# A change to a kernel

A Trainium2 kernel in Tile for eight cores. Each change is traced through the code before it is run; then its result is given, and at the end why.

## The inputs

From the reference program:

~~~python
kernel_name = 'mk_macaron_d1_jaxref_r2_a0cfcf'
_drawn_inputs = setup_float32
def setup_float32(seed: int=0):
    np.random.seed(seed)
    _w = jnp.asarray
    def _L0_attn_setup():
        import jax, jax.numpy as jnp
        import numpy as np
        import math
        B, T, E = (1, 1024, 512)
        H = 16
        D = E // H
        L = 64
        key = jax.random.key(0)
        ks = jax.random.split(key, 7)
        s = lambda fan: 1.0 / math.sqrt(fan)
        return {'hidden_states': jax.random.normal(ks[0], (B, T, E), dtype=jnp.float32), 'Wq': jax.random.normal(ks[1], (E, E), dtype=jnp.float32) * s(E), 'Wk_down': jax.random.normal(ks[2], (L, E), dtype=jnp.float32) * s(E), 'Wv_down': jax.random.normal(ks[3], (L, E), dtype=jnp.float32) * s(E), 'q_to_latent': jax.random.normal(ks[4], (H, D, L), dtype=jnp.float32) * s(D), 'v_up': jax.random.normal(ks[5], (H, L, D), dtype=jnp.float32) * s(L), 'Wout': jax.random.normal(ks[6], (E, E), dtype=jnp.float32) * s(E)}
    _L0_attn_in = _L0_attn_setup()
    def _L0_ffn_setup():
        import jax, jax.numpy as jnp
        import numpy as np
        CAPACITY_RATIO = 0.75
        key = jax.random.key(0)
        k1, k2, k3 = jax.random.split(key, 3)
        B, L, D = (4, 4096, 512)
        x = jax.random.normal(k1, (B, L, D), dtype=jnp.float32)
        w_router = jax.random.normal(k2, (D,), dtype=jnp.float32) * 0.02
        w_block = jax.random.normal(k3, (D, D), dtype=jnp.float32) * 0.02
        return {'x': x, 'w_router': w_router, 'w_block': w_block}
    _L0_ffn_in = _L0_ffn_setup()
    _d = {'L0_attn_hidden_states': _L0_attn_in['hidden_states'], 'L0_attn_Wq': _L0_attn_in['Wq'], 'L0_attn_Wk_down': _L0_attn_in['Wk_down'], 'L0_attn_Wv_down': _L0_attn_in['Wv_down'], 'L0_attn_q_to_latent': _L0_attn_in['q_to_latent'], 'L0_attn_v_up': _L0_attn_in['v_up'], 'L0_attn_Wout': _L0_attn_in['Wout'], 'L0_ffn_w_router': _L0_ffn_in['w_router'], 'L0_ffn_w_block': _L0_ffn_in['w_block']}
    _x0 = _d['L0_attn_hidden_states']
    _d['L0_attn_hidden_states'] = jax.random.normal(jax.random.fold_in(jax.random.key(0), 1), (8, 1024, 512), dtype=_x0.dtype)
    del _x0
    return _d
def setup_float32(seed=0):
    import zlib
    import numpy as np
    out = dict(_drawn_inputs(seed))
    spreads = {}
    factors = {}
    for name, (base, spread) in spreads.items():
        noise = np.random.default_rng([zlib.crc32(name.encode()), seed]).standard_normal(out[name].shape)
        drawn = base * np.exp(spread * noise) if base else spread * noise
        out[name] = jnp.asarray(drawn.astype(out[name].dtype))
    for name, factor in factors.items():
        out[name] = (out[name] * factor).astype(out[name].dtype)
    return out
def setup_inputs():
    return {k: jnp.asarray(v).astype(jnp.bfloat16) for k, v in setup_float32(0).items()}
~~~

## The kernel

This version passes the check below. Lines that stand in the diff are not repeated here, as marked.

~~~python
from concourse import bass, mybir
from concourse.libnrt import PhysicalAddress, get_dma_mask_from_physical, logical_to_physical_core_id
F = mybir.dt.float32
B = mybir.dt.bfloat16
AF = mybir.ActivationFunctionType
ALU = mybir.AluOpType
AX = mybir.AxisListType
PSUM = bass.MemoryType.PSUM
T, E, H, D, L = 1024, 512, 16, 32, 64
NT, KT_, NCH, CW = 8, 4, 4, 256
KSEL = 768
EPS = 1e-5
def input_shard_spec():
    return {"L0_attn_hidden_states": (("core_a", "core_b", "hbm"), None, None)}
def kernel(tc, ins, outs):
    nc = tc.nc
    V, S, G, PE, SP = nc.vector, nc.scalar, nc.gpsimd, nc.tensor, nc.sync
# ... lines 18 to 35 stand in the diff
        q2l = su.tile([128, 4, L], B, name="q2l")
# ... lines 37 to 62 stand in the diff
        q2lT = cst.tile([64, 512], B, name="q2lT")
        woT = cst.tile([128, 4, E], B, name="woT")
# ... lines 65 to 75 stand in the diff
                if h == 0:
# ... lines 77 to 351 stand in the diff
                root = arm.logical - rank
                dst = logical_to_physical_core_id(root, arm.node_id_4)
                pa = PhysicalAddress.from_phys(dst, node_id=arm.node_id_4)
                if rank != 0:
                    mask = get_dma_mask_from_physical(arm.pa.phys, dst)
                    for c in range(NCH):
                        cc.remote_dma(every[c][:, rank, :, :].rearrange("p a d -> p (a d)"), mine[c][:].rearrange("p a d -> p (a d)"),
                                      remote_sem=cc.sems[c], pid=pa.pnc, routing_id=pa.rid, dma_engine_mask=mask)
                else:
                    cc.wait_entry_barrier(synchronizes=[e[:] for e in every])
                    n = sum(bin(get_dma_mask_from_physical(logical_to_physical_core_id(root + r, arm.node_id_4), dst)).count("1") for r in range(1, 8))
                    for c in range(NCH):
                        SP.dma_start(out=out[0, c * 256:(c + 1) * 256, :].rearrange("(a p) d -> p a d", p=128), in_=mine[c][:])
                    for c in range(NCH):
                        cc.wait_inc(cc.sems[c], n, acquire=[every[c][:]])
                        for r in range(1, 8):
                            SP.dma_start(out=out[r, c * 256:(c + 1) * 256, :].rearrange("(a p) d -> p a d", p=128), in_=every[c][:, r, :, :])
        tl_cm.__exit__(None, None, None)
~~~

## The check

Each version is built for the chip and then run in the instruction-level simulator with its race detector on. The run must end, and the outputs must be finite and agree with the reference within bounds. A version can fail by a data race, a semaphore race, a deadlock, NaN or inf, wrong values, a read of memory that it has not written, or a refusal by the build. The simulator fills memory that was never written with NaN and refuses most reads of bytes that still belong to an earlier tile. Tile gives a tile its slot at its first write; tiles of one tag take their slots in the order in which the code first writes them, while other ready work may be reordered; a deadlock over slots is found when the kernel is built.

## Change 1, to the kernel above

~~~diff
--- before.py
+++ after.py
@@ -18,18 +18,25 @@
     x_d = ins["L0_attn_hidden_states"]
     out = outs[0]
     pid = nc.partition_id()
-    with tc.tile_pool(name="cst", bufs=1) as cst:
-        su_cm = tc.tile_pool(name="su", bufs=1)
+    with tc.tile_pool(name="cst", bufs=1) as cst, tc.tile_pool(name="wk", bufs=2, reuse_waits="tile") as wk:
+        psM_cm = tc.tile_pool(name="psM", bufs=1, space=PSUM, reuse_waits="tile")
+        psM = psM_cm.__enter__()
+        psS_cm = tc.tile_pool(name="psS", bufs=5, space=PSUM, reuse_waits="tile")
+        ps = psS_cm.__enter__()
+        su_cm = tc.tile_pool(name="su", bufs=1, reuse_waits="tile")
         su = su_cm.__enter__()
         x_sb = [su.tile([128, 2, E], B, name=f"x{i}") for i in range(4)]
         for i in range(4):
             SP.dma_start(out=x_sb[i][:], in_=x_d[0, i * 256:(i + 1) * 256, :].rearrange("(a p) d -> p a d", p=128))
-        wcol = cst.tile([128, KT_], B, name="wcol")
-        S.dma_start(out=wcol[:], in_=ins["L0_ffn_w_router"][:].rearrange("(k p) -> p k", p=128))
-        wbc = cst.tile([128, E], B, name="wbc")
-        S.dma_start(out=wbc[:], in_=ins["L0_ffn_w_router"][:].unsqueeze(0).to_broadcast([128, E]))
         wb = su.tile([128, KT_, E], B, name="wb")
-        S.dma_start(out=wb[:], in_=ins["L0_ffn_w_block"][:, :].rearrange("(k p) e -> p k e", p=128))
+        SP.dma_start(out=wb[:], in_=ins["L0_ffn_w_block"][:, :].rearrange("(k p) e -> p k e", p=128))
+        wq = su.tile([128, 4, E], B, name="wq")
+        SP.dma_start(out=wq[:], in_=ins["L0_attn_Wq"][:, :].rearrange("(a p) e -> p a e", p=128))
+        wo = su.tile([128, 4, E], B, name="wo")
+        SP.dma_start(out=wo[:], in_=ins["L0_attn_Wout"][:, :].rearrange("(a p) e -> p a e", p=128))
+        wcol = cst.tile([128, KT_, 2], B, name="wcol")
+        S.dma_start(out=wcol[:, :, 0], in_=ins["L0_ffn_w_router"][:].rearrange("(k p) -> p k", p=128))
+        G.memset(wcol[:, :, 1], 1.0)
         wl = su.tile([128, E], B, name="wl")
         S.dma_start(out=wl[0:64, :], in_=ins["L0_attn_Wk_down"][:, :])
         S.dma_start(out=wl[64:128, :], in_=ins["L0_attn_Wv_down"][:, :])
@@ -37,26 +44,20 @@
         S.dma_start(out=q2l[:], in_=ins["L0_attn_q_to_latent"][:, :, :].rearrange("h d l -> (h d) l").rearrange("(a p) l -> p a l", p=128))
         vup = cst.tile([128, H, D], B, name="vup")
         S.dma_start(out=vup[64:128, :, :], in_=ins["L0_attn_v_up"][:, :, :].rearrange("h l d -> l h d"))
-        wq = su.tile([128, 4, E], B, name="wq")
-        SP.dma_start(out=wq[:], in_=ins["L0_attn_Wq"][:, :].rearrange("(a p) e -> p a e", p=128))
-        wo = su.tile([128, 4, E], B, name="wo")
-        SP.dma_start(out=wo[:], in_=ins["L0_attn_Wout"][:, :].rearrange("(a p) e -> p a e", p=128))
+        ones = cst.tile([128, 128], B, name="ones")
+        V.memset(ones[:], 1.0)
         ident = cst.tile([128, 128], B, name="ident")
-        G.memset(ident[:], 0.0)
-        G.affine_select(out=ident[:], in_=ident[:], compare_op=ALU.not_equal, fill=1.0, base=0, pattern=[[-1, 128]], channel_multiplier=1)
+        G.affine_select(out=ident[:], in_=ones[:], compare_op=ALU.is_equal, fill=0.0, base=0, pattern=[[-1, 128]], channel_multiplier=1)
         identf = cst.tile([128, 128], F, name="identf")
         G.tensor_copy(out=identf[:], in_=ident[:])
-        ones = cst.tile([128, 128], B, name="ones")
-        G.memset(ones[:], 1.0)
         onem = cst.tile([128, 128], B, name="onem")
-        G.memset(onem[:], 1.0 / E)
+        V.memset(onem[:], 1.0 / E)
         ut = cst.tile([128, 128], B, name="ut")
-        G.memset(ut[:], 1.0)
-        G.affine_select(out=ut[:], in_=ut[:], compare_op=ALU.is_gt, fill=0.0, base=0, pattern=[[1, 128]], channel_multiplier=-1)
-        epst = cst.tile([128, 1], F, name="epst")
-        G.memset(epst[:], EPS)
+        G.affine_select(out=ut[:], in_=ones[:], compare_op=ALU.is_gt, fill=0.0, base=0, pattern=[[1, 128]], channel_multiplier=-1)
         mhalf = cst.tile([128, 8], F, name="mhalf")
-        G.memset(mhalf[:], -0.5)
+        V.memset(mhalf[:], -0.5)
+        dum = cst.tile([128, 1], F, name="dum")
+        S.activation(out=dum[:], in_=mhalf[:, 0:1], func=AF.Gelu_apprx_tanh)
         wc = cst.tile([128, KT_, E], B, name="wc")
         wqT = cst.tile([128, KT_, E], B, name="wqT")
         wlT = cst.tile([128, KT_, 128], B, name="wlT")
@@ -65,11 +66,18 @@
         x1 = [cst.tile([128, E], F, name=f"x1_{i}") for i in range(NT)]
         s1 = cst.tile([128, NT], F, name="s1")
         s2 = cst.tile([128, NT], F, name="s2")
-        def topk(ps, wk, s_col, tag):
-            cnt = ps.tile([128, NT], F, name=f"cnt{tag}", tag="s")
-            srow = wk.tile([128, T], F, name=f"srow{tag}", tag="srow", bufs=1)
+        Kc = [cst.tile([128, 4, CW], B, name=f"K{c}") for c in range(NCH)]
+        Qc = [cst.tile([128, 4, CW], B, name=f"Q{c}") for c in range(NCH)]
+        Vt = [cst.tile([128, H, 33], B, name=f"V{i}") for i in range(NT)]
+        for i in range(NT):
+            G.memset(Vt[i][:, :, 32:33], 1.0)
+        yu = [cst.tile([128, 2, E], F, name=f"yu{c}") for c in range(NCH)]
+        dl = [cst.tile([128, 2, E], B, name=f"dl{c}") for c in range(NCH)]
+        recs = cst.tile([128, NCH, 4, 2, 4], F, name="recs")
+        def broadcast_scores(pool, wkp, s_col, tag):
+            srow = wkp.tile([128, T], F, name=f"srow{tag}", tag="srow", bufs=1)
             for h in range(2):
-                rp = ps.tile([128, 512], F, name=f"rowp{tag}{h}", tag="s")
+                rp = pool.tile([128, 512], F, name=f"rowp{tag}{h}", tag="s")
                 for i in range(4):
                     ii = h * 4 + i
                     PE.matmul(rp[:, i * 128:(i + 1) * 128], lhsT=s_col[:, ii:ii + 1].to_broadcast([128, 128]), rhs=identf[:], start=True, stop=True)
@@ -77,275 +85,314 @@
                     V.tensor_copy(out=srow[:, :512], in_=rp[:])
                 else:
                     S.copy(out=srow[:, 512:], in_=rp[:])
-            eq = wk.tile([128, NT, 128], B, name=f"eq{tag}", tag="eq", bufs=1)
-            V.tensor_tensor(out=eq[:], in0=srow[:].rearrange("p (i c) -> p i c", c=128), in1=s_col[:].unsqueeze(2).to_broadcast([128, NT, 128]), op=ALU.is_equal)
-            V.tensor_tensor(out=eq[:], in0=eq[:], in1=ut[:].unsqueeze(1).to_broadcast([128, NT, 128]), op=ALU.mult)
-            gs = []
+            eq = wkp.tile([128, NT, 128], B, name=f"eq{tag}", tag="eq", bufs=1)
+            for i in range(NT):
+                V.tensor_scalar(out=eq[:, i, :], in0=srow[:, i * 128:(i + 1) * 128], scalar1=s_col[:, i:i + 1], scalar2=None, op0=ALU.is_equal)
+            G.affine_select(out=eq[:], in_=eq[:], compare_op=ALU.is_gt, fill=0.0, base=0, pattern=[[0, NT], [1, 128]], channel_multiplier=-1)
+            return srow, eq
+        def rank_cols(pool, ptag, wkp, s_col, srow, eq, c, tag):
+            g = wkp.tile([128, NT, CW], B, name=f"G{tag}{c}", tag="G", bufs=4)
+            o = c * CW
             for J in range(NT):
-                g = wk.tile([128, T], B, name=f"G{tag}{J}", tag="G", bufs=8)
-                e = (J + 1) * 128
-                V.tensor_scalar(out=g[:, :e], in0=srow[:, :e], scalar1=s_col[:, J:J + 1], scalar2=None, op0=ALU.is_lt)
-                if e < T:
-                    V.tensor_scalar(out=g[:, e:], in0=srow[:, e:], scalar1=s_col[:, J:J + 1], scalar2=None, op0=ALU.is_le)
-                gs.append(g)
-            for i in range(NT):
+                w = min(max((J + 1) * 128 - o, 0), CW)
+                if w > 0:
+                    V.tensor_scalar(out=g[:, J, :w], in0=srow[:, o:o + w], scalar1=s_col[:, J:J + 1], scalar2=None, op0=ALU.is_lt)
+                if w < CW:
+                    V.tensor_scalar(out=g[:, J, w:], in0=srow[:, o + w:o + CW], scalar1=s_col[:, J:J + 1], scalar2=None, op0=ALU.is_le)
+            cnt = pool.tile([128, 2], F, name=f"cnt{tag}{c}", tag=ptag, **({"bufs": 2} if ptag == "ms" else {}))
+            for a in range(2):
                 for J in range(NT):
-                    PE.matmul(cnt[:, i:i + 1], lhsT=gs[J][:, i * 128:(i + 1) * 128], rhs=ones[:, 0:1], start=(J == 0), stop=False)
-                PE.matmul(cnt[:, i:i + 1], lhsT=eq[:, i, :], rhs=ones[:, 0:1], start=False, stop=True)
+                    PE.matmul(cnt[:, a:a + 1], lhsT=g[:, J, a * 128:(a + 1) * 128], rhs=ones[:, 0:1], start=(J == 0), stop=False)
+                PE.matmul(cnt[:, a:a + 1], lhsT=eq[:, 2 * c + a, :], rhs=ones[:, 0:1], start=False, stop=True)
             return cnt
-        with tc.tile_pool(name="psS", bufs=8, space=PSUM) as ps:
-            cm = ps.tile([128, E], F, name="cm", tag="s")
+        def stats(tiles, tag):
+            mvv = wk.tile([128, 2, 2], F, name=f"mv{tag}", tag="mv")
+            for j in range(2):
+                st = wk.tile([128, 6], F, name=f"st{tag}_{j}", tag="st", bufs=4)
+                V.bn_stats(out=st[:], in_=tiles[j])
+                V.bn_aggr(out=mvv[:, j, :], in_=st[:])
+            ve = wk.tile([128, 2], F, name=f"ve{tag}", tag="ve")
+            V.tensor_scalar(out=ve[:], in0=mvv[:, :, 1], scalar1=EPS, scalar2=None, op0=ALU.add)
+            rs = wk.tile([128, 2], F, name=f"rs{tag}", tag="rs")
+            G.tensor_tensor(out=rs[:], in0=ve[:], in1=mhalf[:, 0:2], op=ALU.pow)
+            return mvv, rs
+        def transposed(src, tag):
+            tp = psM.tile([128, 2, KT_, 128], B, name=f"tp{tag}", tag="ms", bufs=2)
+            for a in range(2):
+                for k in range(KT_):
+                    PE.transpose(tp[:, a, k, :], src[:, a, k * 128:(k + 1) * 128], ident[:])
+            t = wk.tile([128, KT_, 2, 128], B, name=f"xt{tag}", tag="xt")
+            V.tensor_copy(out=t[:].rearrange("p k a c -> p a k c"), in_=tp[:])
+            return t
+        def qkv(c):
+            mv_, rs = stats([x1[2 * c + j][:] for j in range(2)], f"l{c}")
+            xa = wk.tile([128, 2, E], B, name=f"xa{c}", tag="xa", bufs=2)
+            for j in range(2):
+                V.tensor_scalar(out=xa[:, j, :], in0=x1[2 * c + j][:], scalar1=mv_[:, j, 0:1], scalar2=rs[:, j:j + 1], op0=ALU.subtract, op1=ALU.mult)
+            yield
+            xt = transposed(xa, f"a{c}")
+            yield
+            lp = psM.tile([128, CW], F, name=f"lp{c}", tag="ms", bufs=2)
             for k in range(KT_):
-                PE.matmul(cm[:], lhsT=onem[:], rhs=wb[:, k, :], start=(k == 0), stop=(k == KT_ - 1))
-            V.tensor_tensor(out=wc[:], in0=wb[:], in1=cm[:].unsqueeze(1).to_broadcast([128, KT_, E]), op=ALU.subtract)
-            mv = cst.tile([128, NT, 2], F, name="mv1")
-            scp = ps.tile([128, NT], F, name="scp", tag="s")
-            xT = []
-            for i2 in range(4):
-                tp = ps.tile([128, 2, KT_, 128], B, name=f"xtp{i2}", tag="s")
+                PE.matmul(lp[:], lhsT=wlT[:, k, :], rhs=xt[:, k, :, :].rearrange("p a b -> p (a b)"), start=(k == 0), stop=(k == KT_ - 1))
+            lat = wk.tile([128, CW], B, name=f"lat{c}", tag="lat")
+            V.tensor_copy(out=lat[:], in_=lp[:])
+            yield
+            for hq in range(2):
+                qp = psM.tile([128, 2, CW], F, name=f"qp{c}{hq}", tag="ms", bufs=2)
                 for a in range(2):
+                    q = hq * 2 + a
                     for k in range(KT_):
-                        PE.transpose(tp[:, a, k, :], x_sb[i2][:, a, k * 128:(k + 1) * 128], ident[:])
-                t = su.tile([128, 2, KT_, 128], B, name=f"xT{i2}")
-                S.copy(out=t[:], in_=tp[:])
-                xT.append(t)
+                        PE.matmul(qp[:, a, :], lhsT=wqT[:, k, q * 128:(q + 1) * 128], rhs=xt[:, k, :, :].rearrange("p a b -> p (a b)"), start=(k == 0), stop=(k == KT_ - 1))
+                V.tensor_copy(out=Qc[c][:, 2 * hq:2 * hq + 2, :], in_=qp[:])
+                yield
+                kp = psM.tile([128, 2, CW], F, name=f"kp{c}{hq}", tag="ms", bufs=2)
                 for a in range(2):
-                    i = i2 * 2 + a
+                    q = hq * 2 + a
+                    PE.matmul(kp[:, a, :], lhsT=q2lT[:, q * 128:(q + 1) * 128], rhs=lat[0:64, :], start=True, stop=True)
+                V.tensor_copy(out=Kc[c][:, 2 * hq:2 * hq + 2, :], in_=kp[:])
+                yield
+            for j in range(2):
+                vp = psM.tile([128, E], F, name=f"vp{c}{j}", tag="ms", bufs=2)
+                PE.matmul(vp[:], lhsT=lat[64:128, j * 128:(j + 1) * 128], rhs=vup[64:128, :, :].rearrange("p h d -> p (h d)"), start=True, stop=True)
+                V.tensor_copy(out=Vt[2 * c + j][:, :, 0:32], in_=vp[:].rearrange("p (h d) -> p h d", d=32))
+                yield
+        def run(gen):
+            for _ in gen:
+                pass
+        wu = ps.tile([128, 512], F, name="wu", tag="s")
+        for r in range(24):
+            PE.matmul(wu[:, 0:128], lhsT=ones[:], rhs=ones[:], start=True, stop=True)
+        mv = cst.tile([128, NT, 2], F, name="mv1")
+        ssq = cst.tile([128, NT], F, name="ssq")
+        scp = psM.tile([128, NT, 2], F, name="scp", tag="cx")
+        xT = []
+        for i2 in range(4):
+            tp = ps.tile([128, 2, KT_, 128], B, name=f"xtp{i2}", tag="s")
+            for a in range(2):
+                for k in range(KT_):
+                    PE.transpose(tp[:, a, k, :], x_sb[i2][:, a, k * 128:(k + 1) * 128], ident[:])
+            t = su.tile([128, 2, KT_, 128], B, name=f"xT{i2}")
+            S.copy(out=t[:], in_=tp[:])
+            xT.append(t)
+            for a in range(2):
+                i = i2 * 2 + a
+                if i2 < 2:
                     st = su.tile([128, 6], F, name=f"st1_{i}", tag="st", bufs=4)
                     V.bn_stats(out=st[:], in_=x_sb[i2][:, a, :])
                     V.bn_aggr(out=mv[:, i, :], in_=st[:])
-                    for k in range(KT_):
-                        PE.matmul(scp[:, i:i + 1], lhsT=t[:, a, k, :], rhs=wcol[:, k:k + 1], start=(k == 0), stop=(k == KT_ - 1))
-            sumw = cst.tile([128, 1], F, name="sumw")
-            V.reduce_sum(out=sumw[:], in_=wbc[:], axis=AX.X)
-            rstd1 = cst.tile([128, NT], F, name="rstd1")
-            S.activation(out=rstd1[:], in_=mv[:, :, 1], func=AF.Sqrt, bias=epst[:, 0:1])
-            V.reciprocal(out=rstd1[:], in_=rstd1[:])
-            tmp = su.tile([128, NT], F, name="tmp1", tag="tmp")
-            V.tensor_scalar(out=tmp[:], in0=mv[:, :, 0], scalar1=sumw[:, 0:1], scalar2=None, op0=ALU.mult)
-            V.tensor_tensor(out=tmp[:], in0=scp[:], in1=tmp[:], op=ALU.subtract)
-            V.tensor_tensor(out=s1[:], in0=tmp[:], in1=rstd1[:], op=ALU.mult)
-            cnt = topk(ps, su, s1, "a")
-            a1 = cst.tile([128, NT], F, name="a1")
-            c1 = cst.tile([128, NT], F, name="c1")
-            c0 = cst.tile([128, NT], F, name="c0")
+                else:
+                    jk = su.tile([128, E], B, name=f"jk{i}", tag="jk", bufs=2)
+                    S.activation(out=jk[:], in_=x_sb[i2][:, a, :], func=AF.Square, accum_out=ssq[:, i:i + 1])
+                for k in range(KT_):
+                    PE.matmul(scp[:, i, :], lhsT=t[:, a, k, :], rhs=wcol[:, k, :], start=(k == 0), stop=(k == KT_ - 1))
+        swp = psM.tile([128, 1], F, name="swp", tag="ms", bufs=2)
+        for k in range(KT_):
+            PE.matmul(swp[:], lhsT=wcol[:, k, 0:1].to_broadcast([128, 128]), rhs=ones[:, 0:1], start=(k == 0), stop=(k == KT_ - 1))
+        sumw = cst.tile([128, 1], F, name="sumw")
+        V.tensor_copy(out=sumw[:], in_=swp[:])
+        cm = ps.tile([128, E], F, name="cm", tag="s")
+        for k in range(KT_):
+            PE.matmul(cm[:], lhsT=onem[:], rhs=wb[:, k, :], start=(k == 0), stop=(k == KT_ - 1))
+        cms = su.tile([128, E], B, name="cms")
+        S.copy(out=cms[:], in_=cm[:])
+        for k in range(KT_):
+            (G if k < 2 else V).tensor_tensor(out=wc[:, k, :], in0=wb[:, k, :], in1=cms[:], op=ALU.subtract)
+        tmp = su.tile([128, NT], F, name="tmp1", tag="tmp")
+        rstd1 = cst.tile([128, NT], F, name="rstd1")
+        ve1 = su.tile([128, NT], F, name="ve1")
+        V.tensor_scalar(out=ve1[:, 0:4], in0=mv[:, 0:4, 1], scalar1=EPS, scalar2=None, op0=ALU.add)
+        G.tensor_tensor(out=rstd1[:, 0:4], in0=ve1[:, 0:4], in1=mhalf[:, 0:4], op=ALU.pow)
+        V.tensor_scalar(out=mv[:, 4:8, 0], in0=scp[:, 4:8, 1], scalar1=1.0 / E, scalar2=None, op0=ALU.mult)
+        V.tensor_tensor(out=mv[:, 4:8, 1], in0=mv[:, 4:8, 0], in1=mv[:, 4:8, 0], op=ALU.mult)
+        V.scalar_tensor_tensor(out=ve1[:, 4:8], in0=ssq[:, 4:8], scalar=1.0 / E, in1=mv[:, 4:8, 1], op0=ALU.mult, op1=ALU.subtract)
+        V.tensor_scalar(out=ve1[:, 4:8], in0=ve1[:, 4:8], scalar1=0.0, scalar2=EPS, op0=ALU.max, op1=ALU.add)
+        G.tensor_tensor(out=rstd1[:, 4:8], in0=ve1[:, 4:8], in1=mhalf[:, 4:8], op=ALU.pow)
+        V.tensor_scalar(out=tmp[:], in0=mv[:, :, 0], scalar1=sumw[:, 0:1], scalar2=None, op0=ALU.mult)
+        V.tensor_tensor(out=tmp[:], in0=scp[:, :, 0], in1=tmp[:], op=ALU.subtract)
+        V.tensor_tensor(out=s1[:], in0=tmp[:], in1=rstd1[:], op=ALU.mult)
+        srow, eq = broadcast_scores(ps, su, s1, "a")
+        gel = {}
+        def ffn1_gelu(i):
+            hp = ps.tile([128, E], F, name=f"h1_{i}", tag="s")
+            for k in range(KT_):
+                PE.matmul(hp[:], lhsT=xT[i // 2][:, i % 2, k, :], rhs=wc[:, k, :], start=(k == 0), stop=(k == KT_ - 1))
+            g = su.tile([128, E], B, name=f"g1_{i}", tag="g1", bufs=8)
+            S.activation(out=g[:], in_=hp[:], func=AF.Gelu_apprx_tanh, scale=rstd1[:, i:i + 1])
+            gel[i] = g
+        def ffn1_out(c):
+            sl = slice(2 * c, 2 * c + 2)
+            cnt = rank_cols(ps, "s", su, s1, srow, eq, c, "a")
+            a1 = su.tile([128, 2], F, name=f"a1{c}")
+            c1 = su.tile([128, 2], F, name=f"c1{c}")
+            c0 = su.tile([128, 2], F, name=f"c0{c}")
             V.tensor_scalar(out=a1[:], in0=cnt[:], scalar1=KSEL - 0.5, scalar2=0.5, op0=ALU.is_lt, op1=ALU.mult)
-            V.tensor_scalar(out=c1[:], in0=a1[:], scalar1=-1.0, scalar2=0.5, op0=ALU.mult, op1=ALU.add)
-            V.tensor_tensor(out=c1[:], in0=c1[:], in1=rstd1[:], op=ALU.mult)
-            V.tensor_tensor(out=c0[:], in0=c1[:], in1=mv[:, :, 0], op=ALU.mult)
-            V.tensor_scalar(out=c0[:], in0=c0[:], scalar1=-1.0, scalar2=None, op0=ALU.mult)
-            V.tensor_scalar(out=c1[:], in0=c1[:], scalar1=1.0, scalar2=None, op0=ALU.add)
-            for i in range(NT):
-                hp = ps.tile([128, E], F, name=f"h1_{i}", tag="s")
+            V.scalar_tensor_tensor(out=c1[:], in0=a1[:], scalar=0.5, in1=rstd1[:, sl], op0=ALU.subtract, op1=ALU.mult)
+            V.tensor_tensor(out=c0[:], in0=c1[:], in1=mv[:, sl, 0], op=ALU.mult)
+            V.tensor_scalar(out=c1[:], in0=c1[:], scalar1=-1.0, scalar2=1.0, op0=ALU.mult, op1=ALU.add)
+            for a in range(2):
+                i = 2 * c + a
+                y = su.tile([128, E], F, name=f"y1_{i}", tag="y1", bufs=2)
+                G.tensor_scalar(out=y[:], in0=x_sb[c][:, a, :], scalar1=c1[:, a:a + 1], scalar2=c0[:, a:a + 1], op0=ALU.mult, op1=ALU.add)
+                V.scalar_tensor_tensor(out=x1[i][:], in0=gel[i][:], scalar=a1[:, a:a + 1], in1=y[:], op0=ALU.mult, op1=ALU.add)
+        ffn1_gelu(0)
+        ffn1_gelu(1)
+        def wtrans(dst, srcs, parts=128):
+            tq = ps.tile([parts, E], B, name="tw", tag="s")
+            for a in range(4):
+                PE.transpose(tq[:, a * 128:(a + 1) * 128], srcs[a], ident[:])
+            S.copy(out=dst, in_=tq[:])
+        wtrans(wlT[:].rearrange("p a b -> p (a b)"), [wl[:, k * 128:(k + 1) * 128] for k in range(4)])
+        wtrans(q2lT[:], [q2l[:, a, :] for a in range(4)], 64)
+        for k in range(KT_):
+            wtrans(wqT[:, k, :], [wq[:, a, k * 128:(k + 1) * 128] for a in range(4)])
+        ffn1_out(0)
+        run(qkv(0))
+        for i in range(2, NT):
+            ffn1_gelu(i)
+        for c in range(1, 4):
+            ffn1_out(c)
+        for q in range(4):
+            wtrans(woT[:, q, :], [wo[:, a, q * 128:(q + 1) * 128] for a in range(4)])
+        su_cm.__exit__(None, None, None)
+        psS_cm.__exit__(None, None, None)
+        psL_cm = tc.tile_pool(name="psL", bufs=1, space=PSUM, reuse_waits="tile")
+        psL = psL_cm.__enter__()
+        ctxn = {}
+        slots = [0]
+        def attention(c):
+            units = []
+            for q in range(4):
+                full = [(q, sp, j) for sp in range(c) for j in range(4)]
+                diag = [(q, c, j) for j in range(4)]
+                units += (full + diag) if q % 2 == 0 else (diag + full)
+            groups, i = [], 0
+            while i < len(units):
+                cap = 3 if slots[0] % 2 == 0 else 2
+                slots[0] += 1
+                g = [units[i]]
+                i += 1
+                while i < len(units) and len(g) < cap and (units[i][1] == c) == (g[0][1] == c):
+                    g.append(units[i])
+                    i += 1
+                groups.append((g, cap))
+            left = {q: 4 * (c + 1) for q in range(4)}
+            cxt = {}
+            cn = wk.tile([128, 2, E], B, name=f"cn{c}", tag="cn", bufs=2)
+            ctxn[c] = cn
+            def logits(g, cap):
+                diag = g[0][1] == c
+                w = 384 if diag else 512
+                lg = psL.tile([128, cap, 512], F, name=f"lg{c}", tag=f"lg{cap}", bufs=1)
+                for b in range(2):
+                    for u, (q, sp, j) in enumerate(g):
+                        n = 128 if (diag and b) else CW
+                        PE.matmul(lg[:, u, b * CW:b * CW + n], lhsT=Kc[sp][32 * j:32 * j + 32, q, b * 128:(b + 1) * 128],
+                                  rhs=Qc[c][32 * j:32 * j + 32, q, CW - n:CW], start=True, stop=True)
+                p = wk.tile([128, cap, 512], B, name=f"p{c}", tag=f"p{cap}", bufs=3)
+                n = len(g)
+                S.activation(out=p[:, :n, :w], in_=lg[:, :n, :w], func=AF.Exp, scale=0.125)
+                if diag:
+                    v = p[:, :n, :].rearrange("p n (b w) -> p n b w", w=256)[:, :, :, 0:128]
+                    G.affine_select(out=v, in_=v, pattern=[[0, n], [0, 2], [1, 128]], compare_op=ALU.is_ge, fill=0.0, base=0, channel_multiplier=-1)
+                return p
+            def av(g, p):
+                diag = g[0][1] == c
+                for b in range(2):
+                    for u, (q, sp, j) in enumerate(g):
+                        for tt in range(2):
+                            if diag and b and not tt:
+                                continue
+                            first = q not in cxt
+                            if first:
+                                cxt[q] = psM.tile([128, 2, 4, 33], F, name=f"cx{c}_{q}", tag="cx", bufs=1)
+                            o = b * CW + (0 if (diag and b) else tt * 128)
+                            PE.matmul(cxt[q][:, tt, j, :], lhsT=p[:, u, o:o + 128], rhs=Vt[2 * sp + b][:, 4 * q + j, :],
+                                      start=first, stop=True, skip_group_check=True)
+                for (q, sp, j) in g:
+                    left[q] -= 1
+                    if left[q] == 0:
+                        V.reciprocal(out=recs[:, c, q, :, :], in_=cxt[q][:, :, :, 32])
+                        V.tensor_tensor(out=cn[:, :, q * 128:(q + 1) * 128].rearrange("p a (j d) -> p a j d", d=32), in0=cxt[q][:, :, :, 0:32],
+                                        in1=recs[:, c, q, :, :].unsqueeze(3).to_broadcast([128, 2, 4, 32]), op=ALU.mult)
+            pend = []
+            for g, cap in groups:
+                pend.append((g, logits(g, cap)))
+                yield len(groups)
+                if len(pend) > 2:
+                    av(*pend.pop(0))
+            for pp in pend:
+                av(*pp)
+        def post(c):
+            ct = transposed(ctxn[c], f"c{c}")
+            yield
+            x2 = wk.tile([128, 2, E], F, name=f"x2_{c}", tag="x2", bufs=2)
+            for j in range(2):
+                op = psM.tile([128, E], F, name=f"op{c}{j}", tag="ms", bufs=2)
+                for q in range(4):
+                    PE.matmul(op[:], lhsT=ct[:, q, j, :], rhs=woT[:, q, :], start=(q == 0), stop=(q == 3))
+                V.tensor_tensor(out=x2[:, j, :], in0=op[:], in1=x1[2 * c + j][:], op=ALU.add)
+                yield
+            mv_, rs = stats([x2[:, j, :] for j in range(2)], f"f{c}")
+            yield
+            rh = wk.tile([128, 2], F, name=f"rh{c}", tag="rh")
+            V.tensor_scalar(out=rh[:], in0=rs[:], scalar1=0.5, scalar2=None, op0=ALU.mult)
+            xn = wk.tile([128, 2, E], B, name=f"xn{c}", tag="xn", bufs=2)
+            for j in range(2):
+                V.tensor_scalar(out=xn[:, j, :], in0=x2[:, j, :], scalar1=mv_[:, j, 0:1], scalar2=rh[:, j:j + 1], op0=ALU.subtract, op1=ALU.mult)
+            yield
+            G.tensor_tensor(out=yu[c][:], in0=x2[:], in1=xn[:], op=ALU.add)
+            xt = transposed(xn, f"b{c}")
+            yield
+            sp_ = psM.tile([128, 2, 2], F, name=f"sp{c}", tag="ms", bufs=2)
+            for j in range(2):
                 for k in range(KT_):
-                    PE.matmul(hp[:], lhsT=xT[i // 2][:, i % 2, k, :], rhs=wc[:, k, :], start=(k == 0), stop=(k == KT_ - 1))
-                g = su.tile([128, E], B, name=f"g1_{i}", tag="g1", bufs=8)
-                S.activation(out=g[:], in_=hp[:], func=AF.Gelu_apprx_tanh, scale=rstd1[:, i:i + 1])
-                y = su.tile([128, E], F, name=f"y1_{i}", tag="y1", bufs=2)
-                G.tensor_scalar(out=y[:], in0=x_sb[i // 2][:, i % 2, :], scalar1=c1[:, i:i + 1], scalar2=c0[:, i:i + 1], op0=ALU.mult, op1=ALU.add)
-                V.scalar_tensor_tensor(out=x1[i][:], in0=g[:], scalar=a1[:, i:i + 1], in1=y[:], op0=ALU.mult, op1=ALU.add)
-            for k in range(KT_):
-                tq = ps.tile([128, E], B, name=f"tq{k}", tag="s")
-                for a in range(4):
-                    PE.transpose(tq[:, a * 128:(a + 1) * 128], wq[:, a, k * 128:(k + 1) * 128], ident[:])
-                S.copy(out=wqT[:, k, :], in_=tq[:])
-            tl = ps.tile([128, E], B, name="tl", tag="s")
-            for k in range(KT_):
-                PE.transpose(tl[:, k * 128:(k + 1) * 128], wl[:, k * 128:(k + 1) * 128], ident[:])
-            S.copy(out=wlT[:].rearrange("p a b -> p (a b)"), in_=tl[:])
-            tz = ps.tile([64, 512], B, name="tz", tag="s")
-            for a in range(4):
-                PE.transpose(tz[:, a * 128:(a + 1) * 128], q2l[:, a, :], ident[:])
-            S.copy(out=q2lT[:], in_=tz[:])
-            for q in range(4):
-                to = ps.tile([128, E], B, name=f"to{q}", tag="s")
-                for a in range(4):
-                    PE.transpose(to[:, a * 128:(a + 1) * 128], wo[:, a, q * 128:(q + 1) * 128], ident[:])
-                S.copy(out=woT[:, q, :], in_=to[:])
-        su_cm.__exit__(None, None, None)
-        Kc = [cst.tile([128, 4, CW], B, name=f"K{c}") for c in range(NCH)]
-        Vt = [cst.tile([128, H, D], B, name=f"V{i}") for i in range(NT)]
-        yu = [cst.tile([128, E], F, name=f"yu{i}") for i in range(NT)]
-        dl = [cst.tile([128, E], B, name=f"dl{i}") for i in range(NT)]
-        Qc = {}
-        with tc.tile_pool(name="wk", bufs=2, reuse_waits="tile") as wk, tc.tile_pool(name="psL", bufs=1, space=PSUM, reuse_waits="tile") as psL, tc.tile_pool(name="psM", bufs=1, space=PSUM, reuse_waits="tile") as psM:
-            def ln(dst, src, mean_rstd, j):
-                V.tensor_scalar(out=dst, in0=src, scalar1=mean_rstd[0][:, j, 0:1], scalar2=mean_rstd[1][:, j:j + 1], op0=ALU.subtract, op1=ALU.mult)
-            def stats(tiles, tag):
-                mvv = wk.tile([128, 2, 2], F, name=f"mv{tag}", tag="mv")
-                for j in range(2):
-                    st = wk.tile([128, 6], F, name=f"st{tag}_{j}", tag="st", bufs=4)
-                    V.bn_stats(out=st[:], in_=tiles[j][:])
-                    V.bn_aggr(out=mvv[:, j, :], in_=st[:])
-                ve = wk.tile([128, 2], F, name=f"ve{tag}", tag="ve")
-                V.tensor_scalar(out=ve[:], in0=mvv[:, :, 1], scalar1=EPS, scalar2=None, op0=ALU.add)
-                rs = wk.tile([128, 2], F, name=f"rs{tag}", tag="rs")
-                G.tensor_tensor(out=rs[:], in0=ve[:], in1=mhalf[:, 0:2], op=ALU.pow)
-                return mvv, rs
-            def transposed(tiles, tag):
-                tp = psM.tile([128, 2, KT_, 128], B, name=f"tp{tag}", tag="ms", bufs=2)
-                for a in range(2):
-                    for k in range(KT_):
-                        PE.transpose(tp[:, a, k, :], tiles[a][:, k * 128:(k + 1) * 128], ident[:])
-                t = wk.tile([128, KT_, 2, 128], B, name=f"xt{tag}", tag="xt")
-                V.tensor_copy(out=t[:].rearrange("p k a c -> p a k c"), in_=tp[:])
-                return t
-            def qkv(c):
-                mr = stats(x1[2 * c:2 * c + 2], f"l{c}")
-                xa = []
-                for j in range(2):
-                    t = wk.tile([128, E], B, name=f"xa{c}_{j}", tag="xa", bufs=4)
-                    ln(t[:], x1[2 * c + j][:], mr, j)
-                    xa.append(t)
-                xt = transposed(xa, f"a{c}")
-                lp = psM.tile([128, CW], F, name=f"lp{c}", tag="ms", bufs=2)
+                    PE.matmul(sp_[:, j, :], lhsT=xt[:, k, j, :], rhs=wcol[:, k, :], start=(k == 0), stop=(k == KT_ - 1))
+            V.tensor_copy(out=s2[:, 2 * c:2 * c + 2], in_=sp_[:, :, 0])
+            yield
+            hq = wk.tile([128, 2, E], B, name=f"hq{c}", tag="hq")
+            for j in range(2):
+                hp = psM.tile([128, E], F, name=f"h2_{c}{j}", tag="ms", bufs=2)
                 for k in range(KT_):
-                    PE.matmul(lp[:], lhsT=wlT[:, k, :], rhs=xt[:, k, :, :].rearrange("p a b -> p (a b)"), start=(k == 0), stop=(k == KT_ - 1))
-                lat = wk.tile([128, CW], B, name=f"lat{c}", tag="lat")
-                V.tensor_copy(out=lat[:], in_=lp[:])
-                for hq in range(2):
-                    kp = psM.tile([128, 2, CW], F, name=f"kp{c}{hq}", tag="ms", bufs=2)
-                    for a in range(2):
-                        q = hq * 2 + a
-                        PE.matmul(kp[:, a, :], lhsT=q2lT[:, q * 128:(q + 1) * 128], rhs=lat[0:64, :], start=True, stop=True)
-                    V.tensor_copy(out=Kc[c][:, 2 * hq:2 * hq + 2, :], in_=kp[:])
-                qt = wk.tile([128, 4, CW], B, name=f"Q{c}", tag="Q")
-                Qc[c] = qt
-                for hq in range(2):
-                    qp = psM.tile([128, 2, CW], F, name=f"qp{c}{hq}", tag="ms", bufs=2)
-                    for a in range(2):
-                        q = hq * 2 + a
-                        for k in range(KT_):
-                            PE.matmul(qp[:, a, :], lhsT=wqT[:, k, q * 128:(q + 1) * 128], rhs=xt[:, k, :, :].rearrange("p a b -> p (a b)"), start=(k == 0), stop=(k == KT_ - 1))
-                    V.tensor_copy(out=qt[:, 2 * hq:2 * hq + 2, :], in_=qp[:])
-                for j in range(2):
-                    vp = psM.tile([128, E], F, name=f"vp{c}{j}", tag="ms", bufs=2)
-                    PE.matmul(vp[:], lhsT=lat[64:128, j * 128:(j + 1) * 128], rhs=vup[64:128, :, :].rearrange("p h d -> p (h d)"), start=True, stop=True)
-                    V.tensor_copy(out=Vt[2 * c + j][:].rearrange("p h d -> p (h d)"), in_=vp[:])
-            def attention(c):
-                units = []
-                for q in range(4):
-                    full = [(q, sp, j) for sp in range(c) for j in range(4)]
-                    diag = [(q, c, j) for j in range(4)]
-                    units += (full + diag) if q % 2 == 0 else (diag + full)
-                groups, cap, i = [], 3, 0
-                while i < len(units):
-                    g = [units[i]]
-                    i += 1
-                    while i < len(units) and len(g) < cap and (units[i][1] == c) == (g[0][1] == c):
-                        g.append(units[i])
-                        i += 1
-                    groups.append((g, cap))
-                    cap = 5 - cap
-                left = {q: 4 * (c + 1) for q in range(4)}
-                started = set()
-                cxt = {}
-                ctxn = [wk.tile([128, CW], B, name=f"cn{c}_{q}", tag="cn", bufs=8) for q in range(4)]
-                def logits(g, cap):
-                    diag = g[0][1] == c
-                    w = 384 if diag else 512
-                    lg = psL.tile([128, cap, 512], F, name=f"lg{c}", tag=f"lg{cap}", bufs=1)
-                    for b in range(2):
-                        for u, (q, sp, j) in enumerate(g):
-                            n = 128 if (diag and b) else CW
-                            PE.matmul(lg[:, u, b * CW:b * CW + n], lhsT=Kc[sp][32 * j:32 * j + 32, q, b * 128:(b + 1) * 128],
-                                      rhs=Qc[c][32 * j:32 * j + 32, q, CW - n:CW], start=True, stop=True)
-                    p = wk.tile([128, cap, 512], B, name=f"p{c}", tag=f"p{cap}", bufs=3)
-                    n = len(g)
-                    S.activation(out=p[:, :n, :w], in_=lg[:, :n, :w], func=AF.Exp, scale=0.125)
-                    if diag:
-                        v = p[:, :n, :].rearrange("p n (b w) -> p n b w", w=256)[:, :, :, 0:128]
-                        G.affine_select(out=v, in_=v, pattern=[[0, n], [0, 2], [1, 128]], compare_op=ALU.is_ge, fill=0.0, base=0, channel_multiplier=-1)
-                    return p
-                def av(g, p):
-                    diag = g[0][1] == c
-                    for b in range(2):
-                        n = 128 if (diag and b) else CW
-                        o = CW - n
-                        for kind in range(2):
-                            for u, (q, sp, j) in enumerate(g):
-                                if q not in cxt:
-                                    cxt[q] = psM.tile([128, 512], F, name=f"cx{c}_{q}", tag="cx", bufs=1)
-                                h = 4 * q + j
-                                st = (q, j) not in started
-                                started.add((q, j))
-                                left_after = left[q] - 1 if (b == 1 and kind == 1) else left[q]
-                                lhs = Vt[2 * sp + b][:, h, :] if kind == 0 else ones[:, 0:32]
-                                PE.matmul(cxt[q][32 * j:32 * j + 32, kind * CW + o:kind * CW + CW], lhsT=lhs,
-                                          rhs=p[:, u, b * CW:b * CW + n], start=st, stop=True,
-                                          skip_group_check=True, tile_position=(0, 32 * j))
-                    for (q, sp, j) in g:
-                        left[q] -= 1
-                        if left[q] == 0:
-                            r = wk.tile([128, CW], F, name=f"rc{c}_{q}", tag="rc")
-                            V.reciprocal(out=r[:], in_=cxt[q][:, CW:])
-                            V.tensor_tensor(out=ctxn[q][:], in0=cxt[q][:, :CW], in1=r[:], op=ALU.mult)
-                prev = None
-                for g, cap in groups:
-                    p = logits(g, cap)
-                    if prev is not None:
-                        av(*prev)
-                    prev = (g, p)
-                av(*prev)
-                return ctxn
-            def post(c, ctxn):
-                x2 = []
-                for j in range(2):
-                    i = 2 * c + j
-                    op = psM.tile([128, E], F, name=f"op{i}", tag="ms", bufs=2)
-                    for q in range(4):
-                        PE.matmul(op[:], lhsT=ctxn[q][:, j * 128:(j + 1) * 128], rhs=woT[:, q, :], start=(q == 0), stop=(q == 3))
-                    t = wk.tile([128, E], F, name=f"x2_{i}", tag="x2", bufs=4)
-                    V.tensor_tensor(out=t[:], in0=op[:], in1=x1[i][:], op=ALU.add)
-                    x2.append(t)
-                mr = stats(x2, f"f{c}")
-                xn = []
-                for j in range(2):
-                    i = 2 * c + j
-                    t = wk.tile([128, E], B, name=f"xn{i}", tag="xa", bufs=4)
-                    ln(t[:], x2[j][:], mr, j)
-                    xn.append(t)
-                    junk = wk.tile([128, E], F, name=f"jk{i}", tag="jk", bufs=1)
-                    raw = wk.tile([128, 1], F, name=f"raw{i}", tag="raw", bufs=2)
-                    V.scalar_tensor_tensor(out=junk[:], in0=x2[j][:], scalar=mr[0][:, j, 0:1], in1=wbc[:], op0=ALU.subtract, op1=ALU.mult, accum_out=raw[:])
-                    V.tensor_tensor(out=s2[:, i:i + 1], in0=raw[:], in1=mr[1][:, j:j + 1], op=ALU.mult)
-                xt = transposed(xn, f"b{c}")
-                for j in range(2):
-                    i = 2 * c + j
-                    hp = psM.tile([128, E], F, name=f"h2_{i}", tag="ms", bufs=2)
-                    for k in range(KT_):
-                        PE.matmul(hp[:], lhsT=xt[:, k, j, :], rhs=wc[:, k, :], start=(k == 0), stop=(k == KT_ - 1))
-                    hs = wk.tile([128, E], B, name=f"hs{i}", tag="hs")
-                    V.tensor_copy(out=hs[:], in_=hp[:])
-                    u = wk.tile([128, E], B, name=f"u{i}", tag="u")
-                    G.tensor_tensor(out=u[:], in0=hs[:], in1=hs[:], op=ALU.mult)
-                    V.tensor_scalar(out=u[:], in0=u[:], scalar1=0.044715 * 0.7978845608, scalar2=0.7978845608, op0=ALU.mult, op1=ALU.add)
-                    V.tensor_tensor(out=u[:], in0=u[:], in1=hs[:], op=ALU.mult)
-                    S.activation(out=u[:], in_=u[:], func=AF.Tanh)
-                    g2 = wk.tile([128, E], B, name=f"g2{i}", tag="g2")
-                    V.scalar_tensor_tensor(out=g2[:], in0=u[:], scalar=1.0, in1=hs[:], op0=ALU.add, op1=ALU.mult)
-                    V.tensor_scalar(out=g2[:], in0=g2[:], scalar1=0.5, scalar2=None, op0=ALU.mult)
-                    V.tensor_tensor(out=g2[:], in0=g2[:], in1=xn[j][:], op=ALU.subtract)
-                    V.tensor_scalar(out=dl[i][:], in0=g2[:], scalar1=0.5, scalar2=None, op0=ALU.mult)
-                    V.scalar_tensor_tensor(out=yu[i][:], in0=xn[j][:], scalar=0.5, in1=x2[j][:], op0=ALU.mult, op1=ALU.add)
-            qkv(0)
-            cprev = attention(0)
-            for c in range(1, NCH):
-                qkv(c)
-                cn = attention(c)
-                post(c - 1, cprev)
-                cprev = cn
-            post(NCH - 1, cprev)
+                    PE.matmul(hp[:], lhsT=xt[:, k, j, :], rhs=wc[:, k, :], start=(k == 0), stop=(k == KT_ - 1))
+                V.tensor_scalar(out=hq[:, j, :], in0=hp[:], scalar1=0.5, scalar2=None, op0=ALU.mult)
+                yield
+            u = wk.tile([128, 2, E], B, name=f"u{c}", tag="u")
+            G.tensor_tensor(out=u[:], in0=hq[:], in1=hq[:], op=ALU.mult)
+            yield
+            V.tensor_scalar(out=u[:], in0=u[:], scalar1=64 * 0.044715 * 0.7978845608, scalar2=4 * 0.7978845608, op0=ALU.mult, op1=ALU.add)
+            V.tensor_tensor(out=u[:], in0=u[:], in1=hq[:], op=ALU.mult)
+            yield
+            S.activation(out=u[:], in_=u[:], func=AF.Tanh)
+            yield
+            V.scalar_tensor_tensor(out=u[:], in0=u[:], scalar=1.0, in1=hq[:], op0=ALU.add, op1=ALU.mult)
+            V.tensor_tensor(out=dl[c][:], in0=u[:], in1=xn[:], op=ALU.subtract)
+            yield
+        import itertools
+        for c in range(NCH):
+            fill = itertools.chain(qkv(c + 1) if c < 3 else (), post(c - 1) if c else ())
+            nf = (9 if c < 3 else 0) + (13 if c else 0)
+            done = 0
+            for k, n in enumerate(attention(c)):
+                while done < nf and done < (k + 1) * nf / (0.85 * n):
+                    next(fill, None)
+                    done += 1
+            run(fill)
+        run(post(NCH - 1))
+        psL_cm.__exit__(None, None, None)
+        psM_cm.__exit__(None, None, None)
         tl_cm = tc.tile_pool(name="tl", bufs=1, reuse_waits="tile")
         tl_ = tl_cm.__enter__()
         every = [tl_.tile([128, 8, 2, E], B, name=f"ev{c}") for c in range(NCH)]
         mine = [tl_.tile([128, 2, E], B, name=f"mine{c}") for c in range(NCH)]
         with tc.tile_pool(name="psT", bufs=8, space=PSUM, reuse_waits="tile") as ps:
-            cnt = topk(ps, tl_, s2, "b")
-            sel = cst.tile([128, NT], F, name="sel2")
-            V.tensor_scalar(out=sel[:], in0=cnt[:], scalar1=KSEL - 0.5, scalar2=None, op0=ALU.is_lt)
-            for i in range(NT):
-                V.scalar_tensor_tensor(out=mine[i // 2][:, i % 2, :], in0=dl[i][:], scalar=sel[:, i:i + 1], in1=yu[i][:], op0=ALU.mult, op1=ALU.add)
+            srow, eq = broadcast_scores(ps, tl_, s2, "b")
+            for c in range(NCH):
+                cnt = rank_cols(ps, "s", tl_, s2, srow, eq, c, "b")
+                sel = cst.tile([128, 2], F, name=f"sel{c}")
+                V.tensor_scalar(out=sel[:], in0=cnt[:], scalar1=KSEL - 0.5, scalar2=None, op0=ALU.is_lt)
+                for a in range(2):
+                    V.scalar_tensor_tensor(out=mine[c][:, a, :], in0=dl[c][:, a, :], scalar=sel[:, a:a + 1], in1=yu[c][:, a, :], op0=ALU.mult, op1=ALU.add)
         with tc.collective(replica_groups=[list(range(8))], shared_outs=[e[:] for e in every], sems=NCH) as cc:
             for arm in tc.SwitchCoreId([mybir.EngineType.Pool, mybir.EngineType.SP], n=128):
                 rank = arm.logical % 8
~~~

### Trace

1. The diff in order.
 - Head: `wk` joins `cst` in the outer `with`; `psM` and `psS` (5 bufs) open early; `su` opens after them. Load order changes, `wcol` becomes `[128, KT_, 2]`, and `wbc` and `epst` go.
 - Constants: `ones`, `onem` and `mhalf` move to the Vector engine; `ident` and `ut` are selected from `ones`; `dum` is new.
 - `cst` gains `Kc`, `Qc`, `Vt` (33 wide), `yu`, `dl` and `recs`.
 - `topk` splits into `broadcast_scores` and `rank_cols` (tag `G`, 4 bufs of `[128, 8, 256]`).
 - Stage 1: `ssq` by Square, `swp`, `cms`, `ffn1_gelu`, `ffn1_out`, `wtrans`.
 - Attention: token-major `cx` tile `[128, 2, 4, 33]`, generators interleaved by `fill`.
 - `post`: half-scaled `xn`, and `s2` from a matmul.
 - Tail: `psL` and `psM` exit, then `tl` opens with `every`, `mine` and the ranking tiles.

2. PSUM banks. `psM` has tag `ms` with 2 bufs of at most 2 KiB and `cx` with 1: 3 banks. `psS` has 5, total 8. After `psS_cm.__exit__`, `psL` takes `lg3` (3 banks) and `lg2` (2): 8 again. `psT` with 8 opens after both exits. The banks fit exactly.

3. Accumulation in `cx`: do the 8 column groups of one bank clear each other's bits? `start=first` is true only for the first matmul into `cxt[q]`. The Trainium skill's PSUM page allows one first-flagged matmul per bank, with later groups overwriting where the bit is clear, if columns are disjoint. They are, at 33 each, and M=128 covers all quadrants. In `rank_cols`, group a=0 ends before a=1 starts, and `scp` runs each `i` to its end. That closes it.

4. Masks and columns of a diagonal group. The b=0 logits fill 0:256 and b=1 fills 256:384; Exp writes 0:384. The view selects 0:128 and 256:384. `av` reads o=0, o=128, and for b=1 only tt=1 at o=256. Every column read has been written. Column 32 of each `Vt` comes from `G.memset(Vt[i][:, :, 32:33], 1.0)`, so the sum column is defined.

5. Row tiles in `lg`: unit u owns one 2 KiB bank because each is 512 fp32. Both b matmuls of a unit use the same 32j rows, so within one `lg` tile no two row tiles share a bank.

6. Algebra of `post`. `xn` is n/2, `hp` is h/2, `hq` is h/4. `u` becomes h²/16, times 64·0.044715·c plus 4c, times h/4, giving c(h + 0.044715h³). Then (1+tanh)·h/4 is gelu/2, less n/2: equal to the old `dl`. `yu` is x2 + n/2, as before. In `ffn1_out`, c1=(a1−0.5)·rstd, c0=c1·mean, then c1=1−c1: the old values.

7. `rank_cols`, c=1, o=256: J=0 and J=1 give w=0 (all `is_le`), J=2 gives 128, J=3 to 7 give 256. This matches the old (J+1)*128 split. `eq` is masked by c−p>0 as `ut` did. `s2` is now rounded through bf16 `xn` and halved. Halving keeps order, while rounding could move a token near the cut; what that costs against the bounds is not printed.

8. Operand legality. GpSimd reads `cms`, `wb`, `x2`, `xn` and `hq`, all in SBUF. The Vector instructions that touch PSUM take one PSUM input each (`scp` with `tmp`, `op` with `x1`, `cxt[q]` with `recs`). The removed `wbc` and `epst` have no reader left. `wcol` columns 0 and 1 are both written before `scp`.

9. SBUF during stage 1, per partition. `cst`:
 - `x1` 16384, `yu` 16384, `Vt` 8×1056 = 8448, `Kc` 8192, `Qc` 8192, `dl` 8192.
 - `wc`, `wqT` and `woT` 12288; `wlT`, `q2lT` and `vup` 3072; `identf` 512; `ones`, `ident`, `onem` and `ut` 1024; `recs` 512.
 - Small tiles padded to 32: `wcol`, `mhalf`, `dum`, `s1`, `s2`, `ssq`, `sumw`, `rstd1` 256; `mv1` 64; four `sel` 128.
 - Sum 83648.

 `wk`: `xt`, `xa`, `cn`, `xn`, `hq` and `u` at 4096 each = 24576; `lat` 1024; `p3` 9216; `p2` 6144; `x2` 8192; small 384. Sum 49536.

 `su`: `x` 8192, `wb`/`wq`/`wo` 12288, `wl` 1024, `q2l` 512, `xT` 8192, `jk` 2048, `cms` 1024, `srow` 4096, `eq` 2048, `G` 16384, `g1` 8192, `y1` 4096, small 576. Sum 68672.

 Together 201856. The Trainium skill's SBUF page gives about 208 KiB usable, 212992 bytes. Stage 1 fits by 11136.

10. SBUF at the tail: is `wk` gone when `tl` opens? Its only close is the outer `with tc.tile_pool(name="cst", bufs=1) as cst, tc.tile_pool(name="wk", ...)`. The `tl_cm` lines and the collective sit inside that body, and only `su_cm`, `psS_cm`, `psL_cm` and `psM_cm` are exited by hand before `tl` opens. Earlier, `wk` belonged to an inner `with` that ended before `tl_cm`. So `cst` and `wk` are both live: 133184 bytes.

 `tl` holds:
 - `every` 4 × 8·2·512·2 = 65536;
 - `mine` 4 × 2048 = 8192;
 - `srow` 4096, `eq` 2048;
 - `G` 4 × 4096 = 16384.

 Sum 96256. Total 229440.

11. Does any reading of the limit let 229440 in? Usable space is 212992, so the excess is 16448 bytes. Even the whole 224 KiB partition, 229376, is 64 bytes short. The old tail held `cst` without `Qc` and without `wk`, near 172000 bytes, which agrees with the earlier version building. Only an allocator that recycles an open pool's tags could save it, and the printed lines give no such release.

12. Weighing. The PSUM, masks, ranking and algebra hold; the `s2` rounding is a possible small deviation at run time. The space excess does not depend on schedule and is met at build, before any run. The forecast is a refusal for lack of SBUF when `tl` is placed above the still open `wk`.

Verdict before the run: the build refuses it (chance of passing: 14 in 100).

### Result

The version was refused by the build.

~~~text
ValueError: Not enough space for pool "tl" with 94 kb per partition, max_allocated=0 in MemoryType.SB. There was 77.78125 kb per partition left
Pool allocated at kernel.py:422
~~~

## Trying a fix

Step 10 found this fault. The message's pool "tl" with 94 kb is that step's 96256 bytes, and 77.78125 kb is what `cst` and the open `wk` leave. At least 16.21875 kb must leave `tl`; dead `x2` and `xn` slots of `wk` can hold `G` and `eq`.

~~~diff
--- before.py
+++ after.py
@@ -86,5 +86,5 @@
                 else:
                     S.copy(out=srow[:, 512:], in_=rp[:])
-            eq = wkp.tile([128, NT, 128], B, name=f"eq{tag}", tag="eq", bufs=1)
+            eq = (wk if tag == "b" else wkp).tile([128, NT, 128], B, name=f"eq{tag}", tag="xn" if tag == "b" else "eq", bufs=2 if tag == "b" else 1)
             for i in range(NT):
                 V.tensor_scalar(out=eq[:, i, :], in0=srow[:, i * 128:(i + 1) * 128], scalar1=s_col[:, i:i + 1], scalar2=None, op0=ALU.is_equal)
@@ -92,5 +92,5 @@
             return srow, eq
         def rank_cols(pool, ptag, wkp, s_col, srow, eq, c, tag):
-            g = wkp.tile([128, NT, CW], B, name=f"G{tag}{c}", tag="G", bufs=4)
+            g = (wk if tag == "b" else wkp).tile([128, NT, CW], B, name=f"G{tag}{c}", tag="x2" if tag == "b" else "G", bufs=2 if tag == "b" else 4)
             o = c * CW
             for J in range(NT):
~~~

The tail's `G` takes 4096 bytes, as an `x2` slot does, and `eq` 2048, as an `xn` slot does, so `wk` does not grow. `tl` drops by 16384 and 2048 bytes to 77824, which is 76 kb against 77.78125. With two `G` buffers, the third chunk waits for the first chunk's count matmuls, which depend on nothing later, so no slot deadlock follows. Faults hidden by the refusal, such as the `cx` slots or the `s2` rounding, weigh more. Chance of passing: 77 in 100.

The patched version passed the check.

The run confirms that the moved `G` and `eq` let `tl` fit and that no slot deadlock, race or wrong value follows; it was not run on a chip. The two hunks were not tested apart. The patch cures the fault for the check, with `wk` still open. It gives up two of the four `G` buffers of the second ranking, and ties those tiles to the last uses of `x2` and `xn`. Ending `wk` before `tl_cm` is another place to mend.

## Why change 1 failed

The rule comes from the code and the build's answer: a pool keeps its bytes until it is exited, whether or not its tiles are still read, and a later pool gets only what is left. Before the change `wk` sat in an inner `with` that ended above the `tl_cm` lines, so the tail never had to share space with it. While a pool stays open, tiles without `offset=` can use its dead slots again only if they are of that same pool and tag, which is what the patched version does.

On a chip. The build refuses this version, so no program exists and nothing reaches a chip.

The trace in hindsight. Step 10 decided it: it saw that only four pools are exited by hand before `tl` opens and that `wk` is still open there. Its sums recount correctly.

Three points are inexact. Step 1 says that `cst` gains `Kc`, `Qc`, `Vt`, `yu`, `dl` and `recs`; of these only `Qc` and `recs` are new to it, as the removed lines already made the others in `cst`. Step 11 says "the excess is 16448 bytes"; the message gives 94 − 77.78125 kb, which is 16608. The budget it implies is 212832 rather than 212992, and the printed lines do not explain the 160 bytes. Step 9's margin of 11136 rests on the same 212992; against 212832 it would be 10976, so stage 1 still fits.

The result settles step 11's doubt about recycling an open pool's tags: the build gave `tl` none of the space of `wk`. The `s2` rounding left open in step 7 also stands in the patched version, which met the bounds.

To carry over. When a change lifts a pool into an outer `with`, list which pools are still open at each later pool opening and add their bytes to the new request, not only the bytes at the busiest early stage.
